# A change to a kernel

A Trainium2 kernel in raw Bass. Each change is traced through the code before it is run; then its result is given, and at the end why.

## The inputs

From the reference program:

~~~python
kernel_name = 'mk_recurrent_d1_jaxref_r8_78caa7'
~~~

The reference program's inputs, by name, type and shape:

~~~text
L0_attn_hidden_states: float32 [2, 1024, 512]
L0_attn_in_proj_w: float32 [10304, 512]
L0_attn_conv_weight: float32 [6144, 4]
L0_attn_conv_bias: float32 [6144]
L0_attn_dt_bias: float32 [64]
L0_attn_A_log: float32 [64]
L0_attn_D: float32 [64]
L0_attn_norm_weight: float32 [4096]
L0_attn_out_proj_w: float32 [512, 4096]
L0_ffn_lora_A: float32 [8, 16, 512]
L0_ffn_lora_B: float32 [8, 512, 16]
L0_ffn_W: float32 [512, 512]
L0_ffn_bias: float32 [512]
L0_ffn_lora_weights: float32 [8]
~~~

## The kernel

This version passes the check below. Parts that the changes do not touch are left out, as marked.

~~~python
from contextlib import ExitStack
import concourse.bass as bass
from concourse import mybir
F32 = mybir.dt.float32
F32R = mybir.dt.float32r
ALU = mybir.AluOpType
ACT = mybir.ActivationFunctionType
P = 128
SQ = 32
BATCH, SEQ, DM = 2, 1024, 512
HEADS, HD, NS, GROUPS, TAPS = 64, 64, 128, 8, 4
INNER = HEADS * HD
GC = INNER // GROUPS
GH = HEADS // GROUPS
CONV = INNER + 2 * GROUPS * NS
KT = DM // P
XT = GC // P
MT = XT + 2
TT = XT + 1
QUADS = P // SQ
BLK = 512
NCH = SEQ // P
CPB = BLK // P
# ... lines 24 to 30 left out
N = NB * CPB
TOK = BATCH * NCH
# ... lines 33 to 37 left out
TAIL = N - CPB
AHEAD = (N - 1, N - 3, N - 2)
# ... lines 40 to 42 left out
    def wait_ge(self, sem, n):
        if n > self.passed.get(sem.name, 0):
            self.passed[sem.name] = n
            self.engine.wait_ge(sem, n)
def batch(i):
    return i // (NCH * GROUPS)
def group(i):
    return i // NCH
def inner(i):
    return (NCH - 1) * (i // NCH) + min(i % NCH, NCH - 2) + 1
# ... lines 53 to 58 left out
def decayed(i):
    return (NCH - 2) * (i // NCH) + min(i % NCH, NCH - 3) + 1
# ... lines 61 to 64 left out
def conv_early(i):
    nb, r = i // CPB + 1, i % CPB
    return nb * MT + 2 * r - 1 if r and nb < NB else None
def conv_late(i):
    nb, r = i // CPB + 1, i % CPB
    return nb * MT + 2 * r if r < CPB - 1 and nb < NB else None
def taps_done(k):
    return (TAPS - 1) * (k + 1)
def tile_of(k):
    nb, at = divmod(k, MT)
# ... lines 75 to 88 left out
def heads_bc(ap, n=HD):
    return ap.unsqueeze(2).to_broadcast([P, GH, n])
def by_head(ap):
    return ap.rearrange("p (h c) -> p h c", h=GH)
def build(nc, hidden, w_in_t, conv_w, conv_b, dt_bias, a_log, d_skip, norm_w, w_out_t,
          lora_a, lora_b_t, w_ffn_t, ffn_bias, lora_w, out):
    ctx = ExitStack()
    with ctx:
# ... lines 97 to 118 left out
        wout_hi = sb("wout_hi", [P, XT, DM], F32R)
# ... lines 120 to 125 left out
        xw = sb("xw", [P, GC])
        squares = sb("squares", [P, QUADS, TT, SQ])
        x_tok = [sb(f"x_tok{i}", [P, QUADS, XT, SQ]) for i in range(2)]
        b_tok = [sb(f"b_tok{i}", [P, NS]) for i in range(2)]
        square = sb("square", [P, GC])
        square_sum = sb("square_sum", [P, P])
# ... lines 132 to 135 left out
        state = [sb(f"state{i}", [NS, GC]) for i in range(2)]
        prefix_dt = sb("prefix_dt", [P, NCH, P])
        total_bc = sb("total_bc", [P, NCH * HEADS])
# ... lines 139 to 152 left out
        mean_square = sb("mean_square", [P, 2])
        rstd_col = sb("rstd_col", [P, 2])
        half = sb("half", [P, 1])
        eps = sb("eps", [P, 1])
# ... lines 157 to 160 left out
        turned_x, ps_g = bank("turned_x"), bank("ps_g")
        ps_gate, ps_out, ps_y, ps_s = bank("ps_gate"), bank("ps_out"), bank("ps_y"), bank("ps_s")
        turned = [turned_x, ps_g]
        S = {name: sem(name) for name in """
            lora_par par eye loraw lora_b stat mv var half rstd norm turn_x hi lo
            wffn landed_ffn landed_dt mm_ffn ffn_wl ffn_wh ffn_lo biased ffn_copy ffn_act landed_bias ffn_st0 ffn_st1 ffn_st2 ffn_st3
            nega mm_dt z absz e u negc lnu ru cru dt da dexp zero estart dstart pfx mm_pt pt
            st_decays10 st_decays11 st_decays00 st_decays01 st_totals10 st_totals11 st_totals00 st_totals01
            st_prefix0 st_prefix1 landed_totals0 landed_totals1
# ... lines 170 to 178 left out
        landed_tok = [S["landed_tok0"], S["landed_tok1"]]
        landed_x = [sem(f"landed_x{c}") for c in range(NCH)]
        landed_prefix = [sem(f"landed_prefix{c}") for c in range(NCH)]
# ... lines 182 to 188 left out
        landed_totals = [S["landed_totals0"], S["landed_totals1"]]
# ... lines 190 to 202 left out
        def staged(at, cols):
            return stage[at][:, 0:KT * cols].rearrange("p (t c) -> p t c", t=KT)
# ... lines 205 to 215 left out
        def decay_room(i):
            if i in AHEAD:
                at = AHEAD.index(i)
                return stage[1][:, GH * P:] if at == 0 else stage[0][:, (at - 1) * GH * P:at * GH * P]
            return decay[i % 3][:, :]
        def last_room(i):
            return last[AHEAD.index(i)] if i in AHEAD else last[0]
        def decays_landed(i):
            return (landed_ahead[AHEAD.index(i)], 16) if i in AHEAD else (landed_decay[i % 3], 16 * (i // 3 + 1))
        def lasts(i):
            return (S["last_ahead"], AHEAD.index(i)) if i in AHEAD else (S["last"], inner(i))
# ... lines 227 to 242 left out
        def x_of(tokens):
            return tokens[:, :, :, :].rearrange("p a t i -> p t a i")
# ... lines 245 to 262 left out
        def _(e):
# ... lines 264 to 275 left out
            def rate_totals(q):
                b, j = RATES[q]
                first = j * CPB
# ... lines 279 to 298 left out
            def fetch_conv_x(g):
                at = 0 if g == 0 else 1
# ... lines 301 to 324 left out
            def fetch_decays(i):
                b, c = batch(i), i % NCH
                if i == AHEAD[0]:
                    w.wait_ge(S["hi_cx"], KT * BATCH * GROUPS)
                    w.wait_ge(S["lo_cx"], KT * BATCH * GROUPS)
                    w.wait_ge(S["hi_cbc"], KT * BATCH * GROUPS)
                    w.wait_ge(S["lo_cbc"], KT * BATCH * GROUPS)
                elif i in AHEAD:
                    w.wait_ge(S["hi_out"], XT * BATCH * GROUPS)
                    w.wait_ge(S["lo_out"], XT * BATCH * GROUPS)
                else:
                    w.wait_ge(S["mm_in"], i - 2)
# ... lines 337 to 344 left out
            def fetch_rows(i):
                b, c, k, g = batch(i), i % NCH, later(i) - 1, group(i) % GROUPS
                w.wait_ge(S["mm_in"], i - 1)
# ... lines 348 to 351 left out
            def store_turned(i):
                w.wait_ge(S["turned"], i + 1)
                w.wait_ge(landed_tok[i % 2], 32 * (i // 2))
# ... lines 355 to 358 left out
            def fetch_tokens(i):
                w.wait_ge(S["st_turned"], 16 * QUADS * (i + 1))
                if i >= 2:
                    w.wait_ge(S["dtx"], i - 1)
                    w.wait_ge(S["xw"], inner(i - 2))
                    w.wait_ge(S["mm_u"], inner(i - 2))
                e.dma_start(x_tok[i % 2][:, :, :, :].rearrange("p a t i -> p a (t i)"),
                            turned_d[i % 2, :, :, 0:P]).then_inc(landed_tok[i % 2], 16)
                e.dma_start(b_tok[i % 2][:, :].rearrange("p (a i) -> p a i", i=SQ),
                            turned_d[i % 2, :, :, P:P + SQ]).then_inc(landed_tok[i % 2], 16)
# ... lines 369 to 380 left out
            def reload_prefix(i):
                c = i - TURN
                w.wait_ge(S["dtx"], i)
                w.wait_ge(S["last"], inner(i - 1))
                w.wait_ge(S["sdec"], decayed(i - 2))
                w.wait_ge(st_prefix[c // CPB], 16)
                e.dma_start(prefix_dt[:, c, :], prefix_d[:, c, :]).then_inc(landed_prefix[c], 16)
                w.wait_ge(st_totals[1, c // CPB], 16)
                e.dma_start(total_bc[:, c * HEADS:(c + 1) * HEADS],
                            totals_d[1, c].partition_broadcast(P)).then_inc(landed_prefix[c], 16)
            def fetch_last(f):
# ... lines 392 to 396 left out
                elif apart(f):
                    w.wait_ge(S["hi_cx"], KT * BATCH * GROUPS)
                    w.wait_ge(S["lo_cx"], KT * BATCH * GROUPS)
                    w.wait_ge(S["hi_cbc"], KT * BATCH * GROUPS)
                    w.wait_ge(S["lo_cbc"], KT * BATCH * GROUPS)
# ... lines 402 to 404 left out
                for st in ffn_st:
                    w.wait_ge(st, 16 * TOK // CPB)
# ... lines 407 to 409 left out
            def store(f):
                b, c = f // NCH, f % NCH
                w.wait_ge(S["fin2"], f + 1)
                w.wait_ge(S["osum"], N if f == TOK - 1 else 0)
# ... lines 414 to 421 left out
            for i in range(2):
                e.dma_start(dt_raw[:, :, i * HEADS:(i + 1) * HEADS],
                            in_cols(INNER + CONV, HEADS)).then_inc(S["landed_dt"], 16)
# ... lines 425 to 429 left out
            for s in range(STEPS):
# ... lines 431 to 433 left out
                if t is not None:
                    b, c = token(t)
                    w.wait_ge(S["biased"], t + 1)
# ... lines 437 to 449 left out
                if s == 23:
                    store_turned(0)
                    fetch_tokens(0)
            for i in range(N + DRAIN):
                f = finished(i)
                g, at = divmod(i, NCH)
                left = BATCH * GROUPS - 1 - g
                if i + 1 <= TAIL:
                    fetch_decays(i + 1)
                if i == TAIL - 6:
                    fetch_decays(AHEAD[0])
                if i == TAIL - 2:
                    fetch_decays(AHEAD[1])
                    fetch_decays(AHEAD[2])
                if 0 <= i - TURN < NCH:
                    reload_prefix(i)
                    blk, r = divmod(i - TURN, CPB)
                    for c in ((0, 1), (2,), (3,), ())[r]:
                        fetch_normed(blk * CPB + c)
                if i + 1 < N and (i + 1) % NCH:
# ... lines 470 to 475 stand in the diff
                    store(finished(i - 1))
                if f is not None and f <= NCH:
                    fetch_last(f)
# ... lines 479 to 492 stand in the diff
                w.wait_ge(st_decays[b, j], 16)
                w.wait_ge(st_totals[b, j], 16)
                w.wait_ge(st_rows[b, j], 16)
            for st in ffn_st:
                w.wait_ge(st, 16 * TOK // CPB)
            w.wait_ge(S["st_turned"], 16 * QUADS * N)
            for j in range(NBLK):
                w.wait_ge(st_prefix[j], 16)
        @block.scalar
        def _(e):
            w = Waits(e)
            def split_hi(hi, raw, tiles, done):
                for t in tiles:
                    e.activation(hi[:, t, :], raw[:, t, :], ACT.Copy).then_inc(done, 1)
            def split_gate(g, tiles):
                w.wait_ge(landed_stage[0], 32 + 32 * g)
                for t in tiles:
                    w.wait_ge(S["mm_gate"], NCH * g - CPB + t + 1 if g > 0 else 0)
                    e.activation(wgate_hi[:, :, chunk_cols(t)], staged(0, GC)[:, :, chunk_cols(t)],
                                 ACT.Copy).then_inc(S["hi_gate"], 1)
            def split_conv_x(g, tiles):
# ... lines 514 to 518 left out
                split_hi(wconv_hi[:, :, 0:GC], staged(0 if g == 0 else 1, GC), tiles, S["hi_cx"])
            def split_conv_bc(g, tiles):
# ... lines 521 to 523 left out
                split_hi(wconv_hi[:, :, GC:], staged(1, 2 * NS), tiles, S["hi_cbc"])
            def conv(k):
                nb, m, blk, tile = tile_of(k)
                ps, acc = ps_conv[k % 2], xc[nb % 2][:, m, :]
                tap = convw_sb[:, tile, TAPS - 1:TAPS]
                w.wait_ge(S["mm_conv"], k + 1)
                if blk == 0:
                    w.wait_ge(S["edge_sum"], (TAPS - 1) * (nb // NBLK))
                    e.activation(tails[:, m, :], ps[:, BLK - TAPS + 1:], ACT.Copy).then_inc(S["tail"], 1)
                w.wait_ge(S["par"], 128)
                if nb == 0:
                    w.wait_ge(S["ffn_wh"], KT)
                    w.wait_ge(S["ffn_lo"], KT)
                elif nb == 1:
                    w.wait_ge(S["biased"], TOK)
                else:
                    w.wait_ge(S["mm_in"], CPB * (nb - 1))
                    w.wait_ge(S["skip"], CPB * (nb - 1))
                first = 0
                if blk:
                    first = TAPS - 1
                    w.wait_ge(S["edge_sum"], (TAPS - 1) * (nb // NBLK + 1))
                    for c in range(first):
                        e.activation(acc[:, c:c + 1], ps[:, c:c + 1], ACT.Identity, bias=edge[:, m, c:c + 1], scale=tap)
                e.activation(acc[:, first:], ps[:, first:], ACT.Identity, bias=convb_sb[:, tile, 0:1],
                             scale=tap).then_inc(S["tap0"], 1)
            def silu(k):
                nb, m, blk, tile = tile_of(k)
                w.wait_ge(S["taps"], taps_done(k))
                e.activation(xc[nb % 2][:, m, :], xc[nb % 2][:, m, :], ACT.Silu).then_inc(S["silu"], 1)
            def rate(q, part):
                b, j = RATES[q]
                zs, es, us, ds = rate_rooms(q)
                if part == 0:
# ... lines 558 to 561 left out
                    if q == 3:
                        w.wait_ge(S["turn_x"], TOK)
                    w.wait_ge(S["z"], q)
                    e.activation(zs, ps_out[:, :], ACT.Identity,
                                 bias=dtb_sb[:, 0:1]).then_inc(S["z"], 1)
# ... lines 567 to 569 left out
                elif part == 2:
# ... lines 571 to 577 left out
                    e.activation(us, ds, ACT.Exp, scale=-1.0).then_inc(S["ru"], 1)
# ... lines 579 to 581 left out
                elif part == 5:
# ... lines 583 to 586 left out
                    e.activation(prefix_dt[:, j * CPB:(j + 1) * CPB, :],
                                 ps_s[:, :].rearrange("p (c i) -> p c i", i=P), ACT.Copy).then_inc(S["pt"], 1)
# ... lines 589 to 597 left out
            for dst, src in [(dtb_sb[0:HEADS, :], dt_bias), (dtb_sb[HEADS:P, :], dt_bias),
                             (nega_sb[0:HEADS, :], a_log), (nega_sb[HEADS:P, :], a_log),
# ... lines 600 to 602 left out
            def gate_silu(k):
                w.wait_ge(S["mm_gate"], k + 1)
                w.wait_ge(S["yg"], k - CPB + 1 if k >= CPB else 0)
                if k < CPB:
                    w.wait_ge(ffn_st[k], 16 * TOK // CPB)
                e.activation(gate_slot(k), turns(gate_bank(k)), ACT.Silu).then_inc(S["sgate"], 1)
            for s in range(STEPS):
# ... lines 610 to 613 left out
                if 1 <= s <= TOK and s != NORM_AHEAD:
                    norm_hi(s - 1)
                if s == 3:
                    norm_hi(s)
                    for t in range(KT):
                        w.wait_ge(S["ffn_wl"], t + 1)
                        e.activation(wout_hi[:, t, :], ffn_raw[:, t, :], ACT.Copy).then_inc(S["ffn_wh"], 1)
# ... lines 621 to 623 left out
                if CONV_AT < s <= CONV_AT + MT:
                    conv(s - 1 - CONV_AT)
                t = linear_at(s - 1)
                if t is not None:
                    w.wait_ge(S["mm_ffn"], KT + t + 1)
                    w.wait_ge(S["biased"], t - 1)
# ... lines 630 to 639 left out
                for k in {0: (0, 1, 2), 1: (3,), 2: (4, 5)}.get(s - GATE_AT, ()):
                    silu(k)
# ... lines 642 to 650 left out
            def seed(i):
                w.wait_ge(S["skip"], i + 1)
                w.wait_ge(S["lo2"], i if i <= TAIL else i - 1)
                w.wait_ge(S["sgate"], CPB if i < TAIL else N)
                e.activation(y_bank(i)[:, :], skip[:, :], ACT.Copy).then_inc(S["seed"], 1)
            steps = prefix_dt[:, :, :].rearrange("p c i -> p (c i)")
            for i in range(N + DRAIN):
                m, u = i - 1, i - DRAIN
                g, at = divmod(i, NCH)
# ... lines 660 to 678 stand in the diff
                        w.wait_ge(S["pt"], 3 + at // CPB)
                    else:
                        w.wait_ge(landed_prefix[at], 32)
                    w.wait_ge(S["mm_in"], i - 1)
                    first = at * P + HEADS + g % GROUPS * GH
                    for h in range(GH):
# ... lines 685 to 690 stand in the diff
                    if m == 0:
                        w.wait_ge(S["mm_pt"], 2)
# ... lines 693 to 712 stand in the diff
                        w.wait_ge(S["par"], 128)
                        for t in range(XT):
                            tile = g % GROUPS * XT + t
                            e.activation(staged(0, DM)[:, t, :], staged(0, DM)[:, t, :], ACT.Copy,
# ... lines 717 to 723 stand in the diff
                f = finished(i)
                if f is not None:
                    factor, _, landed = last_rooms(f)
                    w.wait_ge(landed, 32 * landings(f))
                    e.activation(factor, factor, ACT.Silu).then_inc(S["ffn_act"], 1)
        @block.vector
        def _(e):
            w = Waits(e)
            def stats_of(t):
# ... lines 733 to 739 left out
                e.tensor_scalar(rstd[:, c:c + 1], mean_var[:, c, 1:2], EPS, None, ALU.add).then_inc(S["var"], 1)
            def norm_apply(t):
# ... lines 742 to 744 left out
                e.tensor_scalar(buf, buf, mean_var[:, c, 0:1], rstd[:, c:c + 1], ALU.subtract,
                                ALU.mult).then_inc(S["norm"], 1)
# ... lines 747 to 756 left out
            def taps(k):
                nb, m, blk, tile = tile_of(k)
                ps, acc = ps_conv[k % 2], xc[nb % 2][:, m, :]
                w.wait_ge(S["tap0"], k + 1)
                for d in range(1, TAPS):
                    w.wait_ge(S["taps"], taps_done(k - 1) + d - 1 if d > 1 else 0)
                    e.scalar_tensor_tensor(acc[:, d:], ps[:, 0:BLK - d], convw_sb[:, tile, TAPS - 1 - d:TAPS - d],
                                           acc[:, d:], ALU.mult, ALU.add).then_inc(S["taps"], 1)
            def turn(i):
                nb = i // CPB
                w.wait_ge(S["silu"], max(conv_no(nb, t) for t in range(TT)) + 1)
                w.wait_ge(S["st_turned"], 16 * QUADS * i)
                e.transpose(squares[:, :, :, :].rearrange("p b t i -> p t b i"),
                            xc[nb % 2][:, 0:TT, block_cols(i % NCH)].rearrange("p t (b j) -> p t b j", j=SQ)
                            ).then_inc(S["turned"], 1)
            def rate(q, part):
                b, j = RATES[q]
                zs, es, us, ds = rate_rooms(q)
                heads = slice(0, HEADS)
                def starts(buf):
                    return buf.rearrange("p (c i) -> p c i", i=P)[heads, :, 0:1]
                if part == 1:
# ... lines 779 to 781 left out
                    e.scalar_tensor_tensor(es, zs, -1.0, zs, ALU.mult, ALU.min).then_inc(S["absz"], 1)
                elif part == 2:
                    w.wait_ge(S["e"], q + 1)
                    e.tensor_scalar(us, es, 1.0, None, ALU.add).then_inc(S["u"], 1)
                    w.wait_ge(S["u"], q + 1)
                    e.scalar_tensor_tensor(es, us, -1.0, es, ALU.add, ALU.subtract).then_inc(S["negc"], 1)
                elif part == 3:
                    w.wait_ge(S["ru"], q + 1)
                    e.tensor_tensor(es, es, us, ALU.mult).then_inc(S["cru"], 1)
# ... lines 791 to 794 left out
                    e.scalar_tensor_tensor(ds, zs, 0.0, ds, ALU.max, ALU.add).then_inc(S["dt"], 1)
                    w.wait_ge(S["dt"], 2 * q + 2)
                    w.wait_ge(S["nega"], 3)
                    e.tensor_scalar(us, ds, nega_sb[:, 0:1], EXP_ZERO, ALU.mult, ALU.max).then_inc(S["da"], 1)
                elif part == 4:
# ... lines 800 to 807 left out
                    e.tensor_tensor_scan(ds[heads, :], es[heads, :], zs[heads, :], 0.0, ALU.mult,
                                         ALU.add).then_inc(S["pfx"], 1)
            for s in range(STEPS):
# ... lines 811 to 818 left out
                if 2 <= s < NORM_AHEAD or NORM_AHEAD + 1 < s <= TOK + 1:
# ... lines 820 to 822 left out
                if s == 1:
                    w.wait_ge(S["lora_par"], 16)
                    e.tensor_scalar(loraw_sb[:, :], loraw_sb[:, :], LORA_SCALE, None, ALU.mult).then_inc(S["loraw"], 1)
                    w.wait_ge(S["wffn"], 32)
                    w.wait_ge(S["loraw"], 1)
                    e.tensor_scalar(lora_bs_sb, lora_b_sb, loraw_sb[:, 0:1], None, ALU.mult).then_inc(S["lora_b"], 1)
                if s == 3:
                    w.wait_ge(S["landed_ffn"], 16)
                    for t in range(KT):
                        w.wait_ge(S["mm_ffn"], t + 1)
                        e.tensor_tensor(ffn_raw[:, t, :], ffn_raw[:, t, :], lora_bank(t)[:, :],
                                        ALU.add).then_inc(S["ffn_wl"], 1)
# ... lines 835 to 840 left out
                if s == 6:
                    w.wait_ge(S["nega"], 2)
                    e.tensor_scalar(nega_sb[:, :], nega_sb[:, :], -1.0, None, ALU.mult).then_inc(S["nega"], 1)
# ... lines 844 to 846 left out
                if CONV_AT < s <= CONV_AT + MT:
                    taps(s - 1 - CONV_AT)
# ... lines 849 to 853 left out
            def fin(f, sums):
                acc = out_sum[:, f % NCH, :]
                factor, addend, _ = last_rooms(f)
                w.wait_ge(S["osum"], sums)
                w.wait_ge(S["ffn_act"], f + 1)
                e.tensor_tensor(acc, acc, factor, ALU.mult).then_inc(S["fin1"], 1)
                w.wait_ge(S["fin1"], f + 1)
                w.wait_ge(S["fin2"], f)
                e.tensor_tensor(acc, acc, addend, ALU.add).then_inc(S["fin2"], 1)
            def fin_in_place(u, f):
                acc = out_sum[:, f % NCH, :]
                w.wait_ge(S["osum"], u - NCH + 1)
                e.scalar_tensor_tensor(ps_out[:, :], ps_out[:, :], rstd_col[:, u % 2:u % 2 + 1], acc, ALU.mult,
                                       ALU.add).then_inc(S["osum"], 1)
            def fin_rest(u, f):
                acc = out_sum[:, f % NCH, :]
                factor, addend, _ = last_rooms(f)
                w.wait_ge(S["osum"], u + 1)
                w.wait_ge(S["ffn_act"], f + 1)
                e.tensor_tensor(ps_out[:, :], ps_out[:, :], factor, ALU.mult).then_inc(S["fin1"], 1)
                w.wait_ge(S["fin1"], f + 1)
                w.wait_ge(S["fin2"], f)
                e.tensor_tensor(acc, ps_out[:, :], addend, ALU.add).then_inc(S["fin2"], 1)
            def step_sizes(i):
                g = group(i) % GROUPS
                return prefix_dt[:, i % NCH, HEADS + g * GH:HEADS + (g + 1) * GH]
            def scan(i):
                d = decay_room(i)
                w.wait_ge(*decays_landed(i))
# ... lines 883 to 888 stand in the diff
                    if i in AHEAD:
                        w.wait_ge(landed_prefix[i % NCH], 32)
                    e.tensor_tensor(last_room(i)[:, :, :], by_head(d)[:, :, P - 1:P].to_broadcast([P, GH, 2]),
                                    step_sizes(i).unsqueeze(2).to_broadcast([P, GH, 2]),
                                    ALU.mult).then_inc(lasts(i)[0], 1)
            def mixing_matrix(i):
                u, d = i - DRAIN, decay_room(i)
                w.wait_ge(*scanned(i))
                w.wait_ge(S["mm_g"], i + 1)
                w.wait_ge(S["var2"], u + 1 if u >= 0 else 0)
                if i < N - 1:
                    w.wait_ge(*lasts(i))
                else:
# ... lines 902 to 920 stand in the diff
                        w.wait_ge(S["pt"], 3 + c // CPB)
                        w.wait_ge(landed_totals[c // CPB], 16)
                    else:
# ... lines 924 to 929 stand in the diff
                    new = state[(group(m) + cm) % 2]
                    w.wait_ge(S["mm_u"], inner(m))
                    w.wait_ge(S["sdec"], decayed(m - 1) if m > 0 else 0)
                    if cm > 0:
                        e.tensor_tensor(new[:, :], ps_s[:, :], new[:, :], ALU.add).then_inc(S["state"], 1)
                    else:
                        w.wait_ge(S["mm_in"], m - 1)
                        e.tensor_copy(new[:, :], ps_s[:, :]).then_inc(S["state"], 1)
                if 0 <= m < N:
# ... lines 939 to 946 stand in the diff
                    acc, scale = out_sum[:, u % NCH, :], rstd_col[:, u % 2:u % 2 + 1]
                    if u < N - 1:
                        w.wait_ge(S["mm_out"], u + 1)
                        w.wait_ge(S["rstd2"], u + 1)
                    if group(u) % GROUPS == 0:
                        if batch(u) > 0:
                            w.wait_ge(S["stored"], 16 * (u % NCH + 1))
                        e.tensor_scalar(acc, ps_out[:, :], scale, None, ALU.mult).then_inc(S["osum"], 1)
                    elif u == N - 1:
                        factor = last_rooms(TOK - 1)[0]
                        fin(TOK - 1, u - NCH + 1)
                        w.wait_ge(S["mm_out"], u + 1)
                        w.wait_ge(S["rstd2"], u + 1)
                        e.scalar_tensor_tensor(factor, ps_out[:, :], scale, factor, ALU.mult,
                                               ALU.mult).then_inc(S["last_out"], 1)
                        w.wait_ge(S["last_out"], 1)
                        w.wait_ge(S["fin2"], TOK)
                        e.tensor_tensor(acc, acc, factor, ALU.add).then_inc(S["osum"], 1)
                    elif finished(i) is not None and in_place(finished(i)):
                        fin_in_place(u, finished(i))
                    else:
                        w.wait_ge(S["osum"], u - NCH + 1)
# ... lines 969 to 974 stand in the diff
                    e.tensor_tensor(ynt_lo[:, :, :], turns(y_bank(m)), ynt_hi[:, :, :].bitcast(F32),
                                    ALU.subtract).then_inc(S["lo2"], 1)
                f = finished(i)
                if f is not None and in_place(f):
# ... lines 979 to 990 stand in the diff
            def split_lo(lo, raw, hi, tiles, done):
                for t in tiles:
                    e.tensor_tensor(lo[:, t, :], raw[:, t, :], hi[:, t, :].bitcast(F32), ALU.subtract).then_inc(done, 1)
            def split_gate(g, tiles):
                for t in tiles:
                    cols = chunk_cols(t)
                    w.wait_ge(S["hi_gate"], XT * g + t + 1)
                    e.tensor_tensor(wgate_lo[:, :, cols], staged(0, GC)[:, :, cols], wgate_hi[:, :, cols].bitcast(F32),
                                    ALU.subtract).then_inc(S["lo_gate"], 1)
            def split_conv_x(g, tiles):
                for t in tiles:
                    w.wait_ge(S["hi_cx"], KT * g + t + 1)
                    split_lo(wconv_lo[:, :, 0:GC], staged(0 if g == 0 else 1, GC), wconv_hi[:, :, 0:GC], [t], S["lo_cx"])
            def split_conv_bc(g, tiles):
                for t in tiles:
                    w.wait_ge(S["hi_cbc"], KT * g + t + 1)
                    split_lo(wconv_lo[:, :, GC:], staged(1, 2 * NS), wconv_hi[:, :, GC:], [t], S["lo_cbc"])
            def split_out(g, tiles):
                for t in tiles:
                    w.wait_ge(S["hi_out"], XT * g + t + 1)
                    split_lo(wout_lo, staged(0, DM), wout_hi, [t], S["lo_out"])
            def edges(g):
                tiles = slice(g % GROUPS * MT, (g % GROUPS + 1) * MT)
                w.wait_ge(S["tail"], MT * (g + 1))
                w.wait_ge(S["tap0"], MT * (2 * g + 1))
                w.wait_ge(S["par"], 128)
                for d in range(TAPS - 1, 0, -1):
                    w.wait_ge(S["edge_sum"], (TAPS - 1) * g + TAPS - 1 - d)
                    e.tensor_tensor(edge_in[:, :, 0:d], tails[:, :, TAPS - 1 - d:],
                                    convw_sb[:, tiles, TAPS - 1 - d:TAPS - d].to_broadcast([P, MT, d]),
                                    ALU.mult).then_inc(S["edge_in"], 1)
                    w.wait_ge(S["edge_in"], (TAPS - 1) * g + TAPS - d)
                    before = convb_sb[:, tiles, :].to_broadcast([P, MT, d]) if d == TAPS - 1 else edge[:, :, 0:d]
                    e.tensor_tensor(edge[:, :, 0:d], edge_in[:, :, 0:d], before,
                                    ALU.add).then_inc(S["edge_sum"], 1)
            def norm_rstd(t):
                c = token(t)[1]
                w.wait_ge(S["var"], t + 1)
                w.wait_ge(S["half"], 1)
                e.tensor_tensor(rstd[:, c:c + 1], rstd[:, c:c + 1], half[:, :], ALU.pow).then_inc(S["rstd"], 1)
            def fin_multiply(f):
# ... lines 1032 to 1034 left out
                w.wait_ge(S["osum"], (b * GROUPS + GROUPS - 1) * NCH + c + 1)
                w.wait_ge(S["ffn_act"], f + 1)
                e.tensor_tensor(acc, acc, factor, ALU.mult).then_inc(S["fin1"], 1)
            def fin_add(f):
# ... lines 1039 to 1041 left out
                e.tensor_tensor(acc, acc, last_rooms(f)[1], ALU.add).then_inc(S["fin2"], 1)
            e.memset(eye8[:, :, :], 0.0).then_inc(S["eye"], 1)
            w.wait_ge(S["eye"], 1)
            e.affine_select(out=eye8[:, :, :], in_=eye8[:, :, :], compare_op=ALU.not_equal, fill=1.0, base=0,
                            pattern=[[0, GH], [-1, P]], channel_multiplier=1).then_inc(S["eye"], 1)
            e.memset(ones[:, :], 1.0).then_inc(S["eye"], 1)
            e.memset(half[:, :], -0.5).then_inc(S["half"], 1)
            e.memset(eps[:, :], EPS).then_inc(S["half"], 1)
            for s in range(STEPS):
                if s == NORM_AHEAD:
                    for t in range(KT):
                        w.wait_ge(S["ffn_wl"], t + 1)
                        w.wait_ge(S["ffn_wh"], t + 1)
                        split_lo(wout_lo, ffn_raw, wout_hi, [t], S["ffn_lo"])
                if s <= NORM_AHEAD:
                    norm_rstd(s)
                if NORM_AHEAD <= s < TOK - 1:
# ... lines 1059 to 1065 left out
                if t is not None:
# ... lines 1067 to 1069 left out
                    e.tensor_tensor(ffn_out[t % CPB], ffn_room[t % 2][:, :], bias_sb, ALU.add).then_inc(S["biased"], 1)
                if 6 <= s < 6 + KT:
                    split_conv_x(0, [s - 6])
                if 10 <= s < 10 + KT:
                    split_conv_bc(0, [s - 10])
                if 17 <= s < 17 + XT:
                    split_gate(0, [s - 17])
            def left_of_state(i):
                k = later(i) - 1
                w.wait_ge(landed_rows[k % 2], 16 * (k // 2 + 1))
                w.wait_ge(S["silu"], conv_no(i // CPB, XT + 1) + 1)
# ... lines 1081 to 1089 stand in the diff
                    w.wait_ge(S["par"], 128)
                    w.wait_ge(S["seed"], i)
                    w.wait_ge(S["biased"], TOK)
# ... lines 1093 to 1098 stand in the diff
                    if at == 1:
                        if g == 0:
                            w.wait_ge(S["last"], inner(i))
                        split_out(g, range(XT))
                    if at == 3 and left:
                        split_conv_x(g + 1, range(KT))
                    if at == 4 and left:
                        split_gate(g + 1, (0, 1))
                    if at == 5 and left:
# ... lines 1108 to 1143 stand in the diff
        @block.tensor
        def _(e):
            w = Waits(e)
            def halves(ps, a, b):
                e.matmul(ps[0:HD, :], a[:, 0:HD], b, start=True, stop=True, skip_group_check=True)
                return e.matmul(ps[HD:, :], a[:, HD:], b, start=True, stop=True, skip_group_check=True)
            def passes(ps, a, b, n, second, third, done):
                (a_hi, a_lo), (b_hi_, b_lo_) = a, b
# ... lines 1152 to 1173 left out
            def lora(tiles):
                for t in tiles:
                    e.matmul(lora_bank(t)[:, :], lora_a_sb[:, t * P:(t + 1) * P], lora_bs_sb, start=True,
                             stop=True).then_inc(S["mm_ffn"], 1)
            def conv(k):
                nb, m, blk, tile = tile_of(k)
                g = nb // NBLK
                ready = NCH + (blk + 1) * CPB
                if m < XT:
                    w.wait_ge(S["hi_cx"], KT * (g + 1))
                else:
                    w.wait_ge(S["hi_cbc"], KT * (g + 1))
                w.wait_ge(S["hi"], ready)
                if nb >= NB // 2:
                    w.wait_ge(landed_xn[blk], 32 * CPB)
                def w_lo_ready():
                    w.wait_ge(S["lo_cx"] if m < XT else S["lo_cbc"], KT * (g + 1))
                def xn_lo_ready():
                    w.wait_ge(S["lo"], ready)
                w.wait_ge(S["taps"], taps_done(k - 2))
                passes(ps_conv[k % 2][:, :], weights(wconv_hi, wconv_lo, chunk_cols(m)),
                       xn_cols(slice(blk * BLK, (blk + 1) * BLK)), KT, w_lo_ready, xn_lo_ready, S["mm_conv"])
            def rate(q, part):
                b, j = RATES[q]
                if part == 0:
# ... lines 1199 to 1202 left out
                    passes(ps_out[:, :], (lambda t: dt_hi[:, t, :], lambda t: dt_lo[:, t, :]),
                           xn_cols(slice(j * BLK, (j + 1) * BLK)), KT,
                           lambda: w.wait_ge(S["lo_dt"], KT), lambda: w.wait_ge(S["lo"], ready), S["mm_dt"])
                elif part == 5:
                    ds = rate_rooms(q)[3]
                    w.wait_ge(S["pfx"], q + 1)
                    w.wait_ge(S["pt"], q)
# ... lines 1210 to 1212 left out
            def gate(k):
                t, blk, group_no = k % XT, k // XT % NBLK, k // NCH
                w.wait_ge(S["ffn_copy"], TOK if k > 0 else TOK - 1)
                w.wait_ge(S["sgate"], k if k > CPB else k - 1)
                w.wait_ge(S["hi_gate"], XT * group_no + t + 1)
                w.wait_ge(S["hi"], TOK if k >= XT else NCH + CPB)
                w.wait_ge(S["lo"], TOK if k >= XT else NCH + CPB)
# ... lines 1220 to 1224 left out
            for s in range(STEPS):
# ... lines 1226 to 1240 left out
                if t is not None:
# ... lines 1242 to 1245 left out
                    passes((ps_y if t % 2 == 0 else ps_gate)[:, :], xn_cols(chunk_cols(c)),
                           weights(wout_hi, wout_lo, slice(0, DM)), KT,
                           lambda: w.wait_ge(S["lo"], t + 1), lambda: w.wait_ge(S["ffn_lo"], KT), S["mm_ffn"])
# ... lines 1249 to 1255 left out
            def sum_squares(u):
                w.wait_ge(S["eye"], 3)
                w.wait_ge(S["sum2"], u + 1)
                w.wait_ge(S["M"], min(u + DRAIN, N))
                halves(ps_g[:, 2 * P:2 * P + 1], square_sum[:, :], ones[:, :]).then_inc(S["mm_ssq"], 1)
# ... lines 1261 to 1264 left out
            def output(u):
                gu = group(u)
                w.wait_ge(S["z"], len(RATES))
                w.wait_ge(S["osum"], u)
# ... lines 1269 to 1272 left out
                w.wait_ge(S["hi_out"], XT * (gu + 1))
                passes(ps_out[:, :], (lambda t: ynt_hi[:, t, :], lambda t: ynt_lo[:, t, :]),
                       weights(wout_hi, wout_lo, slice(0, DM)), XT, lambda: yn_lo_ready(u),
                       lambda: w.wait_ge(S["lo_out"], XT * (gu + 1)), S["mm_out"])
            for i in range(N + DRAIN):
                m, u = i - 1, i - DRAIN
                xb, cc = xc[i // CPB % 2], block_cols(i % NCH)
                cm, gm = m % NCH, group(m)
                if 0 <= u and i <= TAIL:
                    output(u)
                if 0 <= m < N:
# ... lines 1284 to 1286 left out
                    w.wait_ge(S["seed"], m + 1)
                    if cm > 0:
                        w.wait_ge(S["state"], inner(m - 1))
# ... lines 1290 to 1358 left out
~~~

## The check

Each version is built for the chip and then run in the instruction-level simulator with its race detector on. The run must end, and the outputs must be finite and agree with the reference within bounds. A version can fail by a data race, a semaphore race, a deadlock, NaN or inf, wrong values, a read of memory that it has not written, or a refusal by the build. The simulator fills memory that was never written with NaN and refuses most reads of bytes that still belong to an earlier tile.

## Change 1, to the kernel above

~~~diff
--- before.py
+++ after.py
@@ -470,6 +470,7 @@
                     fetch_rows(i + 1)
                 if i + 1 < N:
                     store_turned(i + 1)
+                    fetch_tokens(i + 1)
                 if f is not None and f > NCH:
                     fetch_last(f)
                 if i > 0 and finished(i - 1) is not None:
@@ -479,14 +480,12 @@
                 if i < N and left:
                     if at == 2:
                         fetch_gate(g + 1)
-                    if at == 3:
+                    if at == 4:
                         fetch_conv_bc(g + 1)
-                    if at == 5 and left > 1:
+                    if at == 6 and left > 1:
                         fetch_conv_x(g + 2)
-                    if at == 6:
+                    if at == 7:
                         fetch_out(g + 1)
-                if i + 1 < N:
-                    fetch_tokens(i + 1)
             store(TOK - 1)
             w.wait_ge(S["stored"], 16 * TOK)
             for b, j in RATES:
@@ -660,19 +659,6 @@
                 left = BATCH * GROUPS - 1 - g
                 if 0 <= m < N and conv_late(m) is not None:
                     conv(conv_late(m))
-                if u >= 0:
-                    w.wait_ge(S["mm_ssq"], u + 1)
-                    w.wait_ge(S["rstd2"], u - 1)
-                    w.wait_ge(S["half"], 2)
-                    e.activation(mean_square[:, u % 2:u % 2 + 1], ps_g[:, 2 * P:2 * P + 1], ACT.Identity, bias=eps[:, :],
-                                 scale=1.0 / GC).then_inc(S["var2"], 1)
-                if 0 <= m < N and conv_late(m) is not None:
-                    silu(conv_late(m))
-                if i < N and at == 1:
-                    w.wait_ge(S["scaled"], XT * (g + 1))
-                    w.wait_ge(S["mm_ffn"], KT + TOK)
-                    w.wait_ge(S["mm_out"], NCH * g)
-                    split_hi(wout_hi, staged(0, DM), range(XT), S["hi_out"])
                 if i < N:
                     w.wait_ge(landed_tok[i % 2], 32 * (i // 2 + 1))
                     if batch(i) == 0:
@@ -685,6 +671,8 @@
                         scaled = e.activation(dtx[i % 2][:, h * HD:(h + 1) * HD].rearrange("p (a i) -> p a i", i=SQ),
                                               head_of(x_tok[i % 2], h), ACT.Copy, scale=steps[:, first + h:first + h + 1])
                     scaled.then_inc(S["dtx"], 1)
+                if 0 <= m < N and conv_late(m) is not None:
+                    silu(conv_late(m))
                 if 0 <= m < N:
                     w.wait_ge(S["mm_in"], m + 1)
                     w.wait_ge(S["sum2"], m)
@@ -693,20 +681,32 @@
                         w.wait_ge(S["dstart"], 2)
                         w.wait_ge(st_rows[1, 1], 16)
                     e.activation(square[:, :], y_bank(m)[:, :], ACT.Square).then_inc(S["square"], 1)
-                if i < N and conv_early(i) is not None:
-                    conv(conv_early(i))
+                if u >= 0:
+                    w.wait_ge(S["mm_ssq"], u + 1)
+                    w.wait_ge(S["rstd2"], u - 1)
+                    w.wait_ge(S["half"], 2)
+                    e.activation(mean_square[:, u % 2:u % 2 + 1], ps_g[:, 2 * P:2 * P + 1], ACT.Identity, bias=eps[:, :],
+                                 scale=1.0 / GC).then_inc(S["var2"], 1)
                 if 0 <= m < N:
                     w.wait_ge(S["yg"], m + 1)
                     w.wait_ge(S["mm_out"], m)
                     w.wait_ge(S["mm_dt"], len(RATES))
                     e.activation(ynt_hi[:, :, :], turns(y_bank(m)), ACT.Copy).then_inc(S["hi2"], 1)
+                if i < N and conv_early(i) is not None:
+                    conv(conv_early(i))
+                if i < N:
+                    seed(i)
+                if i < N and at == 1:
+                    w.wait_ge(S["scaled"], XT * (g + 1))
+                    w.wait_ge(S["mm_ffn"], KT + TOK)
+                    w.wait_ge(S["mm_out"], NCH * g)
+                    split_hi(wout_hi, staged(0, DM), range(XT), S["hi_out"])
                 for k in gated(i):
                     gate_silu(k)
                 if i < N:
-                    seed(i)
                     if at == 3 and left:
                         split_gate(g + 1, (0, 1))
-                    if at == 5 and left:
+                    if at == 4 and left:
                         split_gate(g + 1, (2, 3))
                     if at == 0:
                         w.wait_ge(landed_stage[0], 48 + 32 * g)
@@ -717,7 +717,7 @@
                                          scale=normw_sb[:, tile:tile + 1]).then_inc(S["scaled"], 1)
                     if at == 2 and left:
                         split_conv_x(g + 1, range(KT))
-                    if at == 4 and left:
+                    if at == 5 and left:
                         split_conv_bc(g + 1, range(KT))
                     if conv_early(i) is not None:
                         silu(conv_early(i))
@@ -883,6 +883,8 @@
                 w.wait_ge(S["eye"], 2)
                 e.tensor_tensor_scan(d, d, eye8[:, :, :].rearrange("p h i -> p (h i)"), 0.0,
                                      ALU.mult, ALU.add).then_inc(scanned(i)[0], 1)
+            def last_factors(i):
+                d = decay_room(i)
                 if i % NCH < NCH - 1:
                     w.wait_ge(*scanned(i))
                     w.wait_ge(S["xw"], inner(i) - 1 if i <= TAIL else 0)
@@ -902,19 +904,9 @@
                     w.wait_ge(S["last"], inner(TAIL))
                 e.tensor_tensor(by_head(d), by_head(d), ps_g[:, P:2 * P].unsqueeze(1).to_broadcast([P, GH, P]),
                                 ALU.mult).then_inc(S["M"], 1)
-            def scale_x(i):
-                w.wait_ge(landed_tok[i % 2], 32 * (i // 2 + 1))
-                w.wait_ge(*lasts(i))
-                w.wait_ge(S["biased"], TOK)
-                w.wait_ge(S["mm_u"], inner(i) - 1)
-                weight = last_room(i)[:, :, :].rearrange("p (t h) a -> p t (h a)", t=XT)
-                e.tensor_tensor(xw[:, :].rearrange("p (t a i) -> p t a i", t=XT, a=QUADS), x_of(x_tok[i % 2]),
-                                weight.unsqueeze(3).to_broadcast([P, XT, QUADS, SQ]), ALU.mult).then_inc(S["xw"], 1)
             for i in range(N + DRAIN):
                 m, u = i - 1, i - DRAIN
                 cm = m % NCH
-                if 0 <= m < N and conv_late(m) is not None:
-                    taps(conv_late(m))
                 if i < N:
                     b, c = batch(i), i % NCH
                     if b == 0:
@@ -924,6 +916,11 @@
                         w.wait_ge(landed_prefix[c], 32)
                     if i <= TAIL:
                         scan(i)
+                if 0 <= m < N and conv_late(m) is not None:
+                    taps(conv_late(m))
+                if i < N:
+                    if i <= TAIL:
+                        last_factors(i)
                     if i + 1 < N:
                         turn(i + 1)
                 if 0 <= m < N and cm < NCH - 1:
@@ -939,8 +936,6 @@
                     w.wait_ge(S["square"], m + 1)
                     w.wait_ge(S["sgate"], m // CPB * CPB + CPB)
                     e.tensor_tensor(turns(y_bank(m)), turns(y_bank(m)), gate_of(m), ALU.mult).then_inc(S["yg"], 1)
-                if i < N and i % NCH < NCH - 1:
-                    scale_x(i)
                 if TAIL < i < N:
                     mixing_matrix(i)
                 if u >= 0:
@@ -969,6 +964,7 @@
                         e.scalar_tensor_tensor(acc, ps_out[:, :], scale, acc, ALU.mult, ALU.add).then_inc(S["osum"], 1)
                 if TAIL - 3 < i < TAIL:
                     scan(AHEAD[i - TAIL + 3])
+                    last_factors(AHEAD[i - TAIL + 3])
                 if 0 <= m < N:
                     w.wait_ge(S["hi2"], m + 1)
                     w.wait_ge(S["mm_out"], m)
@@ -979,12 +975,13 @@
                     fin_rest(u, f)
                 if u == N - 2:
                     fin(f, u + 1)
+                if i <= TAIL:
+                    mixing_matrix(i)
                 if i < N and conv_early(i) is not None:
                     taps(conv_early(i))
-                if i <= TAIL:
-                    mixing_matrix(i)
                 if i == TAIL - 4:
                     scan(N - 1)
+                    last_factors(N - 1)
         @block.gpsimd
         def _(e):
             w = Waits(e)
@@ -1081,9 +1078,21 @@
                 e.tensor_tensor(cpre[k % 2][:, :, :], cpre[k % 2][:, :, :],
                                 xc[i // CPB % 2][:, XT + 1, block_cols(i % NCH)].unsqueeze(1).to_broadcast(
                                     [P, GH, P]), ALU.mult).then_inc(S["cpre"], 1)
+            def scale_x(i):
+                w.wait_ge(landed_tok[i % 2], 32 * (i // 2 + 1))
+                w.wait_ge(*lasts(i))
+                w.wait_ge(S["biased"], TOK)
+                w.wait_ge(S["mm_u"], inner(i) - 1)
+                weight = last_room(i)[:, :, :].rearrange("p (t h) a -> p t (h a)", t=XT)
+                e.tensor_tensor(xw[:, :].rearrange("p (t a i) -> p t a i", t=XT, a=QUADS), x_of(x_tok[i % 2]),
+                                weight.unsqueeze(3).to_broadcast([P, XT, QUADS, SQ]), ALU.mult).then_inc(S["xw"], 1)
             for i in range(N + DRAIN):
                 m, u = i - 1, i - DRAIN
                 f = finished(i)
+                if i < N and i % NCH == 0:
+                    edges(group(i))
+                if i < N and i % NCH > 0:
+                    left_of_state(i)
                 if i < N:
                     nb, gi = i // CPB, group(i) % GROUPS
                     w.wait_ge(S["silu"], max(conv_no(nb, t) for t in range(XT)) + 1)
@@ -1093,6 +1102,34 @@
                     e.tensor_tensor(turns(skip), xc[nb % 2][:, 0:XT, block_cols(i % NCH)],
                                     dskip_sb[:, gi * XT:(gi + 1) * XT].unsqueeze(2).to_broadcast([P, XT, P]),
                                     ALU.mult).then_inc(S["skip"], 1)
+                if 0 <= m < N:
+                    bm, cm, gm = batch(m), m % NCH, group(m) % GROUPS
+                    w.wait_ge(S["square"], m + 1)
+                    e.tensor_tensor(square[:, 0:2 * P], square[:, 0:2 * P], square[:, 2 * P:], ALU.add).then_inc(S["sum1"], 1)
+                if u >= 0:
+                    col = slice(u % 2, u % 2 + 1)
+                    w.wait_ge(S["var2"], u + 1)
+                    w.wait_ge(S["osum"], u - 1)
+                    e.tensor_tensor(rstd_col[:, col], mean_square[:, col], half[:, :], ALU.pow).then_inc(S["rstd2"], 1)
+                if 0 <= m < N:
+                    w.wait_ge(S["sum1"], m + 1)
+                    w.wait_ge(S["mm_ssq"], m)
+                    e.tensor_tensor(square_sum[:, :], square[:, 0:P], square[:, P:2 * P], ALU.add).then_inc(S["sum2"], 1)
+                    if cm < NCH - 2:
+                        new, dec = state[(group(m) + cm) % 2], state[(group(m) + cm + 1) % 2]
+                        w.wait_ge(S["state"], inner(m))
+                        if bm == 0:
+                            w.wait_ge(S["pt"], 3 + (cm + 1) // CPB)
+                            w.wait_ge(landed_totals[(cm + 1) // CPB], 16)
+                        else:
+                            w.wait_ge(landed_prefix[cm + 1], 32)
+                        w.wait_ge(S["mm_in"], m + 1 if cm > 0 else m)
+                        w.wait_ge(S["sdec"], decayed(m - 1) if m > 0 else 0)
+                        first = (cm + 1) * HEADS + gm * GH
+                        e.tensor_tensor(by_head(dec[:, :]), by_head(new[:, :]), heads_bc(total_bc[:, first:first + GH]),
+                                        ALU.mult).then_inc(S["sdec"], 1)
+                if i < N and i % NCH < NCH - 1:
+                    scale_x(i)
                 if i < N:
                     g, at = divmod(i, NCH)
                     left = BATCH * GROUPS - 1 - g
@@ -1108,36 +1145,6 @@
                         split_conv_bc(g + 1, range(KT))
                     if at == 6 and left:
                         split_gate(g + 1, (2, 3))
-                if i < N and i % NCH > 0:
-                    left_of_state(i)
-                if 0 <= m < N:
-                    bm, cm, gm = batch(m), m % NCH, group(m) % GROUPS
-                    w.wait_ge(S["square"], m + 1)
-                    e.tensor_tensor(square[:, 0:2 * P], square[:, 0:2 * P], square[:, 2 * P:], ALU.add).then_inc(S["sum1"], 1)
-                    w.wait_ge(S["sum1"], m + 1)
-                    w.wait_ge(S["mm_ssq"], m)
-                    e.tensor_tensor(square_sum[:, :], square[:, 0:P], square[:, P:2 * P], ALU.add).then_inc(S["sum2"], 1)
-                if u >= 0:
-                    col = slice(u % 2, u % 2 + 1)
-                    w.wait_ge(S["var2"], u + 1)
-                    w.wait_ge(S["osum"], u - 1)
-                    e.tensor_tensor(rstd_col[:, col], mean_square[:, col], half[:, :], ALU.pow).then_inc(S["rstd2"], 1)
-                if 0 <= m < N:
-                    if cm < NCH - 2:
-                        new, dec = state[(group(m) + cm) % 2], state[(group(m) + cm + 1) % 2]
-                        w.wait_ge(S["state"], inner(m))
-                        if bm == 0:
-                            w.wait_ge(S["pt"], 3 + (cm + 1) // CPB)
-                            w.wait_ge(landed_totals[(cm + 1) // CPB], 16)
-                        else:
-                            w.wait_ge(landed_prefix[cm + 1], 32)
-                        w.wait_ge(S["mm_in"], m + 1 if cm > 0 else m)
-                        w.wait_ge(S["sdec"], decayed(m - 1) if m > 0 else 0)
-                        first = (cm + 1) * HEADS + gm * GH
-                        e.tensor_tensor(by_head(dec[:, :]), by_head(new[:, :]), heads_bc(total_bc[:, first:first + GH]),
-                                        ALU.mult).then_inc(S["sdec"], 1)
-                if i < N and i % NCH == 0:
-                    edges(group(i))
                 if f is not None and not on_vector(f):
                     fin_multiply(f)
                     fin_add(f)
~~~

### Trace

1. Hunks in order.
- Sync queue: `fetch_tokens(i + 1)` moves up beside `store_turned(i + 1)`; stage refills shift (`fetch_conv_bc` 3→4, `fetch_conv_x` 5→6, `fetch_out` 6→7). Touches x_tok, b_tok, stage, landed_tok.
- Scalar: var2 moves below square; `silu(conv_late)` moves below dtx; the `hi_out` split moves down; `conv_early` moves below ynt_hi; `seed(i)` moves above the `hi_out` split and above `for k in gated(i)`; `split_gate` (2,3) 5→4, `split_conv_bc` 4→5. Touches ps_g, y_bank, ynt_hi, wout_hi, seed, sgate.
- Vector: `scan` loses its tail to a new `last_factors`; late taps move below scan; `scale_x` is removed; `mixing_matrix(i)` moves above the early taps; AHEAD scans gain `last_factors`.
- GpSimd: `scale_x` added (xw, x_tok, last); `edges`, `left_of_state`, sum1/sum2, rstd2 and sdec move up.

2. Constants. NCH = 1024/128 = 8, CPB = 512/128 = 4. There are BATCH*GROUPS = 16 groups of 8 chunks, so N = 128; TAIL = N - CPB = 124. The tensor `gate(k)` uses `k // NCH` as group number, so k runs over 0..127.

3. `scale_x` on GpSimd. Operands xw, x_tok and last_room are allocated by `sb` or lie in SBUF staging, so the rule that GpSimd cannot touch PSUM is respected. It waits landed_tok, `lasts(i)`, biased and `mm_u >= inner(i) - 1`. Is the `last` room protected against the next `last_factors`? Take i = 1: vector waits `xw >= inner(1) - 1` = 1, which is scale_x(0) on GpSimd. The tokens fetch waits `xw >= inner(i - 2)`. The increments stay one per call, so both readers are covered by semaphores. This closes.

4. `last_factors(i)` against `mixing_matrix(i)`. The former reads `d` at column P-1 after `wait_ge(*scanned(i))`; the latter overwrites `d` in place after `wait_ge(*lasts(i))` for i < N-1. For i = N-1, N % 8 leaves i % 8 = 7, so `last_factors` issues nothing. AHEAD calls at i = 120 (N-1), 122 and 123 (N-3, N-2) each have their scan just before. Closes on `lasts`.

5. GpSimd sum order. sum1(m) increments, then rstd2(u), then `wait_ge(S["sum1"], m + 1)` and sum2. The same-engine wait remains between the half-sum and its reader. rstd2 waits `var2 >= u+1`. Does var2 need this iteration's sum2? var2(u) waits `mm_ssq >= u+1`; `sum_squares(u)` waits `sum2 >= u+1`, from an m of u, at iteration u+1, which is earlier than u+DRAIN for any DRAIN of at least 2. DRAIN's own line is left out; no verdict rests on it.

6. Scalar square before var2. square(m) waits `mm_in >= m+1` and `sum2 >= m`, the latter from the preceding GpSimd iteration. At i = 2, m = 1: sum2 >= 1 is GpSimd iteration 1. No cycle shows here.

7. `edges(group(i))` at the head of GpSimd's iteration. For g = 1: it waits tail >= 12 and 6 * (2*1+1) = 18 tap0, i.e. all of block 2's convs. Scalar issues those as conv_early and conv_late during block 1, with the late one for m = i-1 excluded at r = 3, so they precede iteration 8. Closes.

8. Sync queue: `fetch_tokens(i+1)` waits `st_turned >= 16*QUADS*(i+2)`, `dtx >= i`, `xw >= inner(i-1)` and `mm_u >= inner(i-1)`. All are for earlier chunks, so putting it before fetch_last and store asks for nothing that those later DMAs supply for chunk i-1. The room waits inside the stage fetches are left out and are not guessed at.

9. `seed(i)` now precedes `gate_silu`. The lines are:
`w.wait_ge(S["sgate"], CPB if i < TAIL else N)` in seed, and `w.wait_ge(S["yg"], k - CPB + 1 if k >= CPB else 0)` in gate_silu, whose activation increments `sgate` by one.
For i = 0 the wait is 4. Whether the first four gates are issued in the set-up loop depends on left-out lines, so trip 0 is undecided.
For a middle trip, i = 60: the wait is again 4, already passed. Harmless.
For i = 124 = TAIL: the wait is sgate >= 128. Which gate_silu calls can have been issued by then?

10. Earliest place of gate_silu(127). It waits yg >= 127 - 4 + 1 = 124. The 124th yg is vector's for m = 123, which waits `square >= m + 1` = 124. The 124th square is scalar's for m = 123, issued in scalar iteration i = 124. Scalar is an in-order queue (strict FIFO, as the Trainium skill's page on TensorE states for ACT), and the waits sit in its instruction stream. So gate_silu(127) cannot have run before iteration 124; placed earlier it would itself block the square it needs.

11. Could it run in iteration 124 before seed(124)? After the change the scalar iteration is: late conv, dtx, late silu, square(123), var2, ynt_hi(123), early conv, `seed(i)`, the at == 1 split (124 % 8 = 4, skipped), then `for k in gated(i): gate_silu(k)`. The call site in the main loop stands only there. The set-up lines left out precede the main loop, and step 10 rules out k = 127 there. So before seed(124) at most 127 gate_silu calls (k = 0..126) have incremented sgate.

12. Can sgate reach 128 by another route? Every printed increment of sgate is in gate_silu, and the tensor side counts it the same way: `w.wait_ge(S["sgate"], k if k > CPB else k - 1)`. Vector's `sgate >= m // CPB * CPB + CPB` tops out at 128 for m = 124..127, consistent with 128 gates in all. No second producer shows.

13. Does the filter in `Waits` drop the wait? It drops n only if not above `passed`. The scalar's earlier sgate waits in seed are 4; 128 is new, so it is emitted. In the earlier order, gate_silu(127) in iteration 124 stood before seed(124), with yg >= 124 already met by ynt_hi(123)'s own wait; that order satisfied the wait. The new order makes scalar wait on its own later instruction.

14. Other engines cannot release it. Tensor may finish gate(127), but only scalar's gate_silu raises sgate. Tensor then waits `seed >= 125`, and vector's yg(124) needs square(124), after the stall. Sync's final stores never come.

15. Weighing. The moved scale_x, last_factors and sum order close on their semaphores. The certain fault is the self-wait of scalar at i = 124: seed(124) needs sgate 128 while the 128th increment lies behind it in the same queue. It holds on every schedule. No earlier race was found in the printed lines. Forecast: the run stops in deadlock.

Verdict before the run: it deadlocks (chance of passing: 3 in 100).

### Result

The version deadlocked.

~~~text
DeadlockException: Deadlock detected!
simulate(): machine quiescent with 22 timeline(s) still parked — deadlock:
  core 0 I-11291: parked on SemWait { wait: SyncWait { sync_type: semaphore, id: 209, ant_name: Some("s_mm_u"), wait_mode: sem_ge_imm, wait_value: Some(110), wait_reg: None }, receive_overhead_ns: 11 }
  core 0 I-14587: parked on SemWait { wait: SyncWait { sync_type: semaphore, id: 123, ant_name: Some("s_ffn_act"), wait_mode: sem_ge_imm, wait_value: Some(11), wait_reg: None }, receive_overhead_ns: 35 }
  core 0 I-2339: parked on SemWait { wait: SyncWait { sync_type: semaphore, id: 208, ant_name: Some("s_mm_in"), wait_mode: sem_ge_imm, wait_value: Some(125), wait_reg: None }, receive_overhead_ns: 0 }
  core 0 I-24826: parked on SemWait { wait: SyncWait { sync_type: semaphore, id: 210, ant_name: Some("s_seed"), wait_mode: sem_ge_imm, wait_value: Some(125), wait_reg: None }, receive_overhead_ns: 12 }
  core 0 I-7035: parked on SemWait { wait: SyncWait { sync_type: semaphore, id: 207, ant_name: Some("s_sgate"), wait_mode: sem_ge_imm, wait_value: Some(128), wait_reg: None }, receive_overhead_ns: 8 }
[cut]
~~~

## Trying a fix

Steps 9 to 13 found this fault: the message, cut after five of its 22 timelines, has one parked on `s_sgate` for 128, `seed(124)` ahead of `gate_silu(127)`; `s_seed` for 125 is its consequence. The repair must put the last gates before `seed` at `TAIL`, leaving earlier trips moved.

~~~diff
--- before.py
+++ after.py
@@ -695,5 +695,5 @@
                 if i < N and conv_early(i) is not None:
                     conv(conv_early(i))
-                if i < N:
+                if i < TAIL:
                     seed(i)
                 if i < N and at == 1:
@@ -704,4 +704,6 @@
                 for k in gated(i):
                     gate_silu(k)
+                if TAIL <= i < N:
+                    seed(i)
                 if i < N:
                     if at == 3 and left:
~~~

At trip 124 the last gates again precede the seed that counts them, and their `yg` wait for 124 needs only the square issued earlier in that trip. Trips 0 to 123 keep the order that the run already got past. Later trips need no further gates. The remaining risk is a fault in the last trips or the drain, which the stall hid, or a race reported only at the end; the printed semaphore counts there show none. Chance of passing: 85 in 100.

The patched version passed the check.

The pass confirms that the stall is gone and that no second fault stood behind it in the simulator; the patched version was not run on a chip. The patch cures the fault and gives up only the early `seed` at trip 124. The forecast's "needs only the square" is false: vector's `yg(123)` also waits `w.wait_ge(S["sgate"], m // CPB * CPB + CPB)`, which is 124 there.

## Why change 1 failed

The rule that decides the case is that a wait in an in-order queue cannot be met by a later instruction of that queue. It rests on the code and on the Trainium skill's TensorE page, which calls ACT strict FIFO. Before the change, `seed(i)` stood after the gate loop, and that order protected it. A chip would hang too.

The trace in hindsight. The trace's forecast was right; steps 9 to 13 decided it.

Step 8 says that all the waits of `fetch_tokens(i + 1)` are for earlier chunks. That is false for the first: `st_turned >= 16*QUADS*(i+2)` counts chunk i+1's own store, which `store_turned(i + 1)` issues just before it on the same queue. The step's conclusion still holds.

Step 9 left trip 0 open because of left-out lines, and the failing run got past it. Step 8 did not guess at the unprinted room waits of the stage fetches; the patched version passed with those fetches as the change placed them. Step 15 found no other fault, and the pass agrees.

To carry over. When an instruction is moved ahead of others on the same in-order queue, check for every trip, above all where its wait threshold jumps, that the increments it needs are not issued later on that queue.
